# A change to a kernel

A Trainium2 kernel in raw Bass. Each change is traced through the code before it is run; then its result is given, and at the end why.

## The inputs

From the reference program:

~~~python
kernel_name = 'mk_seq_postln_d2_jaxref_r8_3eb1c5'
~~~

The reference program's inputs, by name, type and shape:

~~~text
L0_attn_x: float32 [16, 256, 128]
L0_attn_norm_scale: float32 [128]
L0_attn_wq: float32 [128, 16, 64]
L0_attn_wk: float32 [128, 16, 64]
L0_attn_wv: float32 [128, 16, 64]
L0_attn_w_out: float32 [16, 64, 128]
L0_attn_b_out: float32 [128]
L0_ffn_router_w: float32 [128, 8]
L0_ffn_router_b: float32 [8]
L0_ffn_sw1: float32 [128, 256]
L0_ffn_sb1: float32 [256]
L0_ffn_sw2: float32 [256, 128]
L0_ffn_sb2: float32 [128]
L0_ffn_rw1: float32 [8, 128, 256]
L0_ffn_rb1: float32 [8, 256]
L0_ffn_rw2: float32 [8, 256, 128]
L0_ffn_rb2: float32 [8, 128]
L1_attn_Wqkv: float32 [384, 128]
L1_attn_Wproj: float32 [128, 128]
L1_attn_bproj: float32 [128]
L1_ffn_router_w: float32 [8, 128]
L1_ffn_w1: float32 [8, 512, 128]
L1_ffn_w2: float32 [8, 128, 512]
~~~

## The kernel

This version passes the check below. Parts that the changes do not touch are left out, as marked.

~~~python
import concourse.bass as bass
from concourse import mybir
from contextlib import ExitStack
F32 = mybir.dt.float32
ALU = mybir.AluOpType
ACT = mybir.ActivationFunctionType
AX = mybir.AxisListType
P = 128
ROWS, S, D = 16, 256, 128
NT = S // P
H, DH = 16, 64
HP = H // 2
E = 8
HID0, HID1 = 256, 512
M0, M1 = HID0 // P, HID1 // P
# ... lines 16 to 80 stand in the diff
def count_units(it):
    seen = {k: 0 for k in BANKS}
    for units in [PRE] + [pe_units(i) for i in range(it)]:
        for _, bank in units:
            seen[bank] += 1
    return seen
class Iteration:
    def __init__(self, it, step, banks):
        self.it, self.step, self.banks = it, step, banks
        self.a, self.b, self.c = it < ROWS, 1 <= it <= ROWS, 2 <= it <= ROWS + 1
        self.next = it < ROWS - 1
        seen, self.nth = count_units(it), {}
        self.per = {k: 0 for k in BANKS}
        for name, bank in pe_units(it):
# ... lines 95 to 97 left out
    def at(self, lag, per, k):
        return (self.it - lag) * per + k + self.step * per
    def fill(self, name, before=0):
        bank, n = self.nth[name]
        return self.banks[bank][1], n - before + self.step * self.per[bank]
    def drain(self, name, before=0):
        bank, n = self.nth[name]
        return self.banks[bank][2], n - before + self.step * self.per[bank]
    def bank(self, name):
        return self.banks[self.nth[name][0]][0]
class Before(Iteration):
    def __init__(self, banks):
        self.it, self.step, self.banks = -1, 0, banks
        self.a = self.b = self.c = False
        self.next = True
        self.nth, self.per = {"HT": ("A0", 1)}, {k: 0 for k in BANKS}
def transformer_blocks(nc, x_in, norm_scale, wq_in, wk_in, wv_in, wo_in, b_out_in,
# ... lines 115 to 117 left out
    with ctx:
        def sb(name, *shape):
            return ctx.enter_context(nc.sbuf_tensor(name, list(shape), F32))
        def sem(name):
            return ctx.enter_context(nc.semaphore(name))
        wq, wk, wv = (sb(n, P, H * DH) for n in ("wq", "wk", "wv"))
        wo = sb("wo", P, HP, D)
        nscale = sb("nscale", P, 1)
        b_out = sb("b_out", P, 1, D)
        bproj = sb("bproj", P, 1, D)
        router0 = sb("router0", P, E)
        router0_b = sb("router0_b", P, 1, E)
        router1 = sb("router1", P, E)
        up0 = sb("up0", P, E + 1, HID0)
        up0_b = sb("up0_b", P, E + 1, M0)
        down0 = sb("down0", P, E + 1, M0, D)
        down0_b = sb("down0_b", E + 1, D)
        wqkv1 = sb("wqkv1", P, 3 * D)
        wproj = sb("wproj", P, D)
        up1 = sb("up1", P, E, HID1)
        down1 = sb("down1", P, E, M1, D)
        ident = sb("ident", P, P)
        minus_half, ln_eps, rms_eps, one_over_d = (sb(n, P, NT) for n in ("minus_half", "ln_eps", "rms_eps", "one_over_d"))
        x_row = sb("x_row", P, NT, D)
        x_plus = sb("x_plus", P, NT, D)
        squares = sb("squares", P, NT, D)
        sum_sq = sb("sum_sq", P, NT)
        mean_sq = sb("mean_sq", P, NT)
        rms_inv = sb("rms_inv", P, NT)
        h_row = sb("h_row", P, NT, D)
        hT = sb("hT", P, S)
# ... lines 149 to 155 stand in the diff
        oT = sb("oT", P, HP, S)
        y1 = sb("y1", P, NT, D)
        x1 = sb("x1", P, NT, D)
        x1T = sb("x1T", P, S)
        hid0 = sb("hid0", P, E + 1, M0, S)
        y2 = sb("y2", P, NT, D)
        x2 = sb("x2", P, NT, D)
# ... lines 163 to 173 stand in the diff
        aoT = sb("aoT", P, S)
        y3 = sb("y3", P, NT, D)
        x3 = sb("x3", P, NT, D)
        x3T = sb("x3T", P, S)
        hid1 = sb("hid1", P, E, M1, S)
        y4 = sb("y4", P, NT, D)
        x4 = sb("x4", P, NT, D)
        logits = [sb(f"logits{i}", P, NT, E) for i in range(2)]
        top8 = [sb(f"top8_{i}", P, NT, 8) for i in range(2)]
        top2 = [sb(f"top2_{i}", P, NT, 8) for i in range(2)]
        marked = [sb(f"marked{i}", P, NT, E) for i in range(2)]
        shifted = [sb(f"shifted{i}", P, NT, E) for i in range(2)]
        rexp = [sb(f"rexp{i}", P, NT, E) for i in range(2)]
        rsum = [sb(f"rsum{i}", P, NT) for i in range(2)]
        gates = [sb(f"gates{i}", P, NT, E + 1) for i in range(2)]
        gates0T = sb("gates0T", E + 1, S)
# ... lines 190 to 193 left out
        banks = {}
        for n in BANKS:
            t = ctx.enter_context(nc.psum_tensor(f"bank_{n}", [P, 512], F32))
            banks[n] = (t, sem(f"filled_{n}"), sem(f"drained_{n}"))
        w_loaded = sem("w_loaded")
        consts_ready = sem("consts_ready")
        wq_scaled = sem("wq_scaled")
        x_loaded = sem("x_loaded")
        sq_ready = sem("sq_ready")
        rms_ready = sem("rms_ready")
        h_ready = sem("h_ready")
        xplus_ready = sem("xplus_ready")
        max_ready = sem("max_ready")
        stats_ready = [sem(f"stats_ready{i}") for i in range(4)]
        std_ready = [sem(f"std_ready{i}") for i in range(4)]
        ln_ready = [sem(f"ln_ready{i}") for i in range(4)]
        shifted_ready = [sem(f"shifted_ready{i}") for i in range(2)]
        rexp_ready = [sem(f"rexp_ready{i}") for i in range(2)]
        gates_ready = sem("gates_ready")
# ... lines 213 to 218 stand in the diff
        def run(eng, body, before=None):
            if before:
                before(Before(banks))
            for it in range(FIRST):
                body(Iteration(it, 0, banks))
            with eng.Fori(0, LAST - FIRST + 1) as step:
                body(Iteration(FIRST, step, banks))
            for it in range(LAST + 1, ROWS + 2):
# ... lines 227 to 232 stand in the diff
        def _(sp):
            def load(dst, src):
                sp.dma_start(dst, src).then_inc(w_loaded, 16)
                n_loads[0] += 16
            def load_x(row):
                sp.dma_start(x_row[:], x_in[row, :, :].rearrange("(t p) d -> p t d", p=P)).then_inc(x_loaded, 16)
            def replicate(src, n):
                return bass.AP(src.tensor, src.offset, [[0, P], [1, n]])
            load_x(0)
            sp.dma_start(nscale[:], norm_scale.rearrange("(p a) -> p a", a=1)).then_inc(stored, 16)
            for dst, src in ((wv, wv_in), (wq, wq_in), (wk, wk_in)):
                load(dst[:], src.rearrange("d h e -> d (h e)"))
            load(wo[:], wo_in.rearrange("h e d -> (h e) d").rearrange("(s p) d -> p s d", p=P))
            load(b_out[:, 0, :], replicate(b_out_in, D))
            load(bproj[:, 0, :], replicate(bproj_in, D))
            load(router0_b[:, 0, :], replicate(router0_b_in, E))
            load(router0[:], router0_in)
            load(router1[:], router1_in)
            load(up0[:, 0:E, :], rw1_in.rearrange("e d h -> d e h"))
            load(up0[:, E, :], sw1_in)
            load(up0_b[:, 0:E, :], rb1_in)
            load(up0_b[:, E, :], sb1_in)
            load(down0[:, 0:E, :, :].rearrange("p e k d -> p (e k) d"), rw2_in.rearrange("e h d -> (e h) d").rearrange("(k p) d -> p k d", p=P))
            load(down0[:, E, :, :], sw2_in.rearrange("(k p) d -> p k d", p=P))
            load(down0_b[0:E, :], rb2_in)
            load(down0_b[E:E + 1, :], sb2_in.rearrange("(a d) -> a d", a=1))
# ... lines 259 to 262 left out
            def body(v):
                if v.next:
                    sp.wait_ge(h_ready, v.at(0, 1, 1))
                    sp.wait_ge(xplus_ready, v.at(0, 1, 1))
                    load_x(v.it + 1 + v.step)
                if v.c:
                    sp.wait_ge(ln_ready[3], v.at(2, 1, 1))
                    sp.dma_start(out[v.it - 2 + v.step, :, :].rearrange("(t p) d -> p t d", p=P), x4[:]).then_inc(stored, 16)
            run(sp, body)
            sp.wait_ge(stored, 16 * (ROWS + 1))
        @block.gpsimd
        def _(pool):
            g = nc.gpsimd
            g.memset(ident[:], 0.0).then_inc(consts_ready, 1)
            pool.wait_ge(consts_ready, 1)
            g.affine_select(out=ident[:], in_=ident[:], compare_op=ALU.not_equal, fill=1.0, base=0,
# ... lines 279 to 281 left out
            for i in range(2):
                g.memset(top2[i][:], -3.0e38)
                g.memset(gates[i][:, :, E:E + 1], 1.0)
            g.memset(ln_eps[:], LN_EPS)
            g.memset(rms_eps[:], RMS_EPS)
            g.memset(one_over_d[:], 1.0 / D).then_inc(consts_ready, 1)
            pool.wait_ge(consts_ready, 2)
            pool.wait_ge(w_loaded, n_loads[0])
            def inverse_std(v, i, lag):
                pool.wait_ge(stats_ready[i], v.at(lag, 1, 1))
                settled(pool, g.tensor_tensor(var_eps[i][:], mv[i][:, :, 1], ln_eps[:], ALU.add))
                g.tensor_tensor(std_inv[i][:], var_eps[i][:], minus_half[:], ALU.pow).then_inc(std_ready[i], 1)
            def rms(v):
                pool.wait_ge(sq_ready, v.at(-1, 1, 1))
                settled(pool, g.tensor_tensor(mean_sq[:], sum_sq[:], one_over_d[:], ALU.mult))
                settled(pool, g.tensor_tensor(mean_sq[:], mean_sq[:], rms_eps[:], ALU.add))
                g.tensor_tensor(rms_inv[:], mean_sq[:], minus_half[:], ALU.pow).then_inc(rms_ready, 1)
            def plus(v):
                pool.wait_ge(x_loaded, v.at(-1, 16, 16))
# ... lines 301 to 325 stand in the diff
            def before(v):
                rms(v)
                plus(v)
            run(pool, body, before)
        @block.scalar
        def _(act):
            sc = nc.scalar
            act.wait_ge(w_loaded, n_loads[0])
            act.wait_ge(consts_ready, 2)
            sc.activation(wq[:], wq[:], ACT.Copy, scale=float(DH) ** -0.5).then_inc(wq_scaled, 1)
            def squares_of(v):
                act.wait_ge(x_loaded, v.at(-1, 16, 16))
                for t in range(NT):
                    ins = sc.activation(squares[:, t, :], x_row[:, t, :], ACT.Square, accum_out=sum_sq[:, t:t + 1])
                ins.then_inc(sq_ready, 1)
            def copy_out(v, name, dst, src):
                act.wait_ge(*v.fill(name))
                sc.activation(dst, src, ACT.Copy).then_inc(v.drain(name)[0], 1)
            def v_out(v, n):
                t, half = n // 2, n % 2
                copy_out(v, f"V{n}", v_aug[:, t, half * 8:half * 8 + 8, 0:DH],
                         v.bank(f"V{n}")[:, :].rearrange("p (h e) -> p h e", e=DH))
            def qk_out(v, s):
                copy_out(v, f"QK{s}", qk[:, s % 2], v.bank(f"QK{s}")[:, :].rearrange("p (a n) -> p a n", a=2))
# ... lines 350 to 356 stand in the diff
                copy_out(v, f"T{h}", probsT[:, h % 2], v.bank(f"T{h}")[:, :].rearrange("p (k q) -> p k q", k=NT))
            def router_exp(v, i):
                lag = i + 1
# ... lines 360 to 366 stand in the diff
                for m in range(M0):
                    ins = sc.activation(hid0[:, u, m, :], v.bank(f"U0_{u}")[:, m * S:(m + 1) * S], ACT.Gelu,
                                        bias=up0_b[:, u, m:m + 1])
                ins.then_inc(v.drain(f"U0_{u}")[0], 1)
            def gelu1(v, u):
                act.wait_ge(*v.fill(f"U1_{u}"))
# ... lines 373 to 423 stand in the diff
            ve = nc.vector
            dve.wait_ge(w_loaded, n_loads[0])
            dve.wait_ge(stored, 16)
            dve.wait_ge(consts_ready, 2)
            def head_max(v, h):
# ... lines 429 to 437 stand in the diff
                settled(dve, ve.reciprocal(row_inv[:], o[:, :, DH]))
                ve.tensor_tensor(o_row[:, s % 2].rearrange("p t j e -> p (t j) e"), o[:, :, 0:DH],
                                 row_inv[:].rearrange("p (n a) -> p n a", a=1).broadcast_to([P, NT * 2, DH]),
                                 ALU.mult).then_inc(v.drain(f"O{s}")[0], 1)
            def ln_stats(v, i, y, lag):
                for t in range(NT):
                    settled(dve, ve.bn_stats(stats[i][:, t, :], y[:, t, :]))
                for t in range(NT):
                    ins = ve.bn_aggr(mv[i][:, t, :], stats[i][:, t, :])
                ins.then_inc(stats_ready[i], 1)
            def ln_apply(v, i, y, dst, lag):
                dve.wait_ge(std_ready[i], v.at(lag, 1, 1))
                for t in range(NT):
                    ins = ve.tensor_scalar(dst[:, t, :], y[:, t, :], mv[i][:, t, 0:1], std_inv[i][:, t:t + 1],
                                           ALU.subtract, ALU.mult)
                ins.then_inc(ln_ready[i], 1)
            def route(v, i):
                for t in range(NT):
                    settled(dve, ve.max(top8[i][:, t, :], logits[i][:, t, :]))
                settled(dve, ve.tensor_copy(top2[i][:, :, 0:2], top8[i][:, :, 0:2]))
                for t in range(NT):
                    settled(dve, ve.match_replace(marked[i][:, t, :], top2[i][:, t, :], logits[i][:, t, :], -3.0e38))
                ve.tensor_tensor(shifted[i][:], logits[i][:], top8[i][:, :, 0:1].broadcast_to([P, NT, E]),
                                 ALU.subtract).then_inc(shifted_ready[i], 1)
                settled(dve, ve.tensor_tensor(marked[i][:], marked[i][:], logits[i][:], ALU.not_equal))
            def gate(v, i, lag):
                dve.wait_ge(rexp_ready[i], v.at(lag, 1, 1))
                settled(dve, ve.reduce_sum(rsum[i][:], rexp[i][:], AX.X))
                settled(dve, ve.reciprocal(rsum[i][:], rsum[i][:]))
                settled(dve, ve.tensor_tensor(marked[i][:], marked[i][:], rexp[i][:], ALU.mult))
                ins = ve.tensor_tensor(gates[i][:, :, 0:E], marked[i][:], rsum[i][:].rearrange("p (t a) -> p t a", a=1).broadcast_to([P, NT, E]),
                                       ALU.mult)
# ... lines 470 to 502 stand in the diff
            def input_norm(v):
                dve.wait_ge(rms_ready, v.at(-1, 1, 1))
                dve.wait_ge(x_loaded, v.at(-1, 16, 16))
                for t in range(NT):
                    ins = ve.tensor_scalar(h_row[:, t, :], x_row[:, t, :], rms_inv[:, t:t + 1], None, ALU.mult)
# ... lines 508 to 589 stand in the diff
                    input_norm(v)
            run(dve, body, input_norm)
        @block.tensor
        def _(pe):
            te = nc.tensor
            pe.wait_ge(consts_ready, 2)
            pe.wait_ge(w_loaded, n_loads[0])
            pe.wait_ge(wq_scaled, 1)
            def tokens(t):
                return slice(t * P, (t + 1) * P)
            def transpose_row(bank, src):
                for t in range(NT):
                    ins = te.transpose(bank[0:src.shape[2], tokens(t)], src[:, t, :], ident[:])
                return ins
            def wait_drained(v, name, source):
                if v.nth[source][0] != v.nth[name][0]:
                    pe.wait_ge(*v.drain(source))
            def unit(v, name):
# ... lines 608 to 617 stand in the diff
                    h = int(name[1:])
                    s, r = h // 2, slice(h % 2 * DH, h % 2 * DH + DH)
                    wait_drained(v, name, f"QK{s}")
                    for t in range(NT):
                        ins = te.matmul(bank[:, t * S:(t + 1) * S], qk[r, s % 2, 0, tokens(t)], qk[r, s % 2, 1, :], start=True, stop=True)
                    return ins
                if name[0] == "T":
                    h = int(name[1:])
# ... lines 626 to 632 stand in the diff
                    wait_drained(v, name, f"O{s}")
                    return transpose_row(bank, o_row[:, s % 2].rearrange("p t j e -> p t (j e)"))
                if name == "OUT":
                    wait_drained(v, name, f"OT{HP - 1}")
                    for t in range(NT):
                        for s in range(HP):
                            ins = te.matmul(bank[:, tokens(t)], oT[:, s, tokens(t)], wo[:, s, :], start=s == 0, stop=s == HP - 1)
# ... lines 640 to 645 stand in the diff
                        for t in range(NT):
                            col = (t * 2 + j) * (DH + 1)
                            for k in range(NT):
                                ins = te.matmul(bank[:, col:col + DH + 1], probsT[:, j, k, tokens(t)], v_aug[:, k, h, :],
                                                start=k == 0, stop=k == NT - 1)
                    return ins
                if name == "X1T":
                    pe.wait_ge(ln_ready[0], v.at(0, 1, 1))
                    return transpose_row(bank, x1)
                if name == "X2T":
                    pe.wait_ge(ln_ready[1], v.at(1, 1, 1))
                    return transpose_row(bank, x2)
                if name == "X3T":
                    pe.wait_ge(ln_ready[2], v.at(1, 1, 1))
                    return transpose_row(bank, x3)
                if name == "HT":
                    pe.wait_ge(h_ready, v.at(-1, 1, 1))
                    return transpose_row(bank, h_row)
                if name in ("R0", "R1"):
                    xT, w = ((x1T, router0), (x3T, router1))[int(name[1])]
                    wait_drained(v, name, "X1T" if name == "R0" else "X3T")
                    for t in range(NT):
                        ins = te.matmul(bank[:, t * E:(t + 1) * E], xT[:, tokens(t)], w[:], start=True, stop=True)
                    return ins
                if name == "WT0":
                    pe.wait_ge(gates_ready, v.at(1, 1, 1))
                    return transpose_row(bank, gates[0])
                if name[:3] == "U0_":
                    e = int(name[3:])
                    for m in range(M0):
                        ins = te.matmul(bank[:, m * S:(m + 1) * S], up0[:, e, tokens(m)], x1T[:], start=True, stop=True)
                    return ins
                if name[:3] == "U1_":
                    u = int(name[3:])
                    for m in range(2):
                        ins = te.matmul(bank[:, m * S:(m + 1) * S], up1[:, u // 2, tokens(u % 2 * 2 + m)], x3T[:], start=True, stop=True)
                    return ins
                if name == "D0base":
                    wait_drained(v, name, "WT0")
                    for t in range(NT):
                        for k in range(M0):
# ... lines 687 to 696 stand in the diff
                                                down[:, e, k, :], start=k == 0, stop=k == m - 1)
                    return ins
                if name in ("LQ0", "LQ1"):
                    t = int(name[2])
                    wait_drained(v, name, "X2T")
                    return te.matmul(bank[:, 0:3 * D], x2T[:, tokens(t)], wqkv1[:], start=True, stop=True)
                if name == "AOT":
                    pe.wait_ge(ao_ready, v.at(1, NT, NT))
                    return transpose_row(bank, ao[:].rearrange("p t h d -> p t (h d)"))
                assert name == "PROJ"
                wait_drained(v, name, "AOT")
                for t in range(NT):
                    ins = te.matmul(bank[:, tokens(t)], aoT[:, tokens(t)], wproj[:], start=True, stop=True)
                return ins
            def drained_ht(v):
                if v.it == 0:
                    return banks["A0"][2], 1
                bank, n = Iteration(v.it - 1, v.step, banks).nth["HT"]
                return banks[bank][2], n + v.step * v.per[bank]
            def body(v):
                for name, bank in (pe_units(v.it) if v.it >= 0 else PRE):
                    free, count = v.drain(name, before=1)
                    if v.it > 0 or count:
                        pe.wait_ge(free, count)
                    unit(v, name).then_inc(v.fill(name)[0], 1)
# ... lines 722 to 747 left out
~~~

## The check

Each version is built for the chip and then run in the instruction-level simulator with its race detector on. The run must end, and the outputs must be finite and agree with the reference within bounds. A version can fail by a data race, a semaphore race, a deadlock, NaN or inf, wrong values, a read of memory that it has not written, or a refusal by the build. The simulator fills memory that was never written with NaN and refuses most reads of bytes that still belong to an earlier tile.

## Change 1, to the kernel above

~~~diff
--- before.py
+++ after.py
@@ -16,65 +16,48 @@
 NH1, DH1 = 16, 8
 LN_EPS, RMS_EPS = 1e-5, 1e-6
 FIRST, LAST = 2, ROWS - 2
-def slot_fill(it, s):
+FILL_B = {(0, 0): ["WT0"], (0, 1): ["D0p0", "D0p1"], (1, 0): ["D0p2"], (1, 1): ["D0p3", "D0base"],
+          (2, 1): ["X2T"], (3, 0): ["LQ0", "LQ1"]}
+FILL_C = {(2, 0): ["D1e0"], (2, 1): ["D1e1"], (3, 1): ["D1e2"], (4, 0): ["D1e3"], (5, 0): ["D1e4"],
+          (6, 0): ["D1e5"]}
+def fill_units(it, s, place):
     b, c = 1 <= it <= ROWS, 2 <= it <= ROWS + 1
-    out = []
-    if b:
-        out += {0: ["D0base", "D0p0", "D0p1"], 1: ["D0p2", "D0p3"], 2: ["X2T"], 3: ["LQ0", "LQ1"],
-                6: [], 7: ["AOT", "PROJ"]}.get(s, [])
-    if c:
-        out += {3: ["D1p0"], 4: ["D1p1"], 5: ["D1p2"], 6: ["D1p3"]}.get(s, [])
-    return out
+    return (FILL_B.get((s, place), []) if b else []) + (FILL_C.get((s, place), []) if c else [])
 def pe_units(it):
     a, b, c, nxt = it < ROWS, 1 <= it <= ROWS, 2 <= it <= ROWS + 1, it < ROWS - 1
     order = []
-    turn = {"A": 0, "F": 0, "G": 0}
-    def put(name, ring):
-        banks = {"A": ["A0", "A1"], "F": ["F0", "F1"], "G": ["F0", "F1", "T0", "T1"]}.get(ring, [ring])
-        order.append((name, banks[turn.get(ring, 0) % len(banks)]))
-        if ring in turn:
-            turn[ring] += 1
-    if a:
-        for n in ["V0", "V1", "V2", "V3", "QK0", "QK1"]:
-            put(n, "A")
-        put("S0", "S0")
-        put("S1", "S1")
-    if b:
-        put("WT0", "F")
+    rings = {"A": ["A0", "A1"], "F": ["F0", "F1"], "G": ["F0", "F1", "T0", "T1"]}
+    turn = {k: 0 for k in rings}
+    def put(ring, *names, on=True):
+        for name in names if on else ():
+            banks = rings.get(ring, [ring])
+            order.append((name, banks[turn.get(ring, 0) % len(banks)]))
+            if ring in turn:
+                turn[ring] += 1
+    put("A", "QK0", on=a)
+    put("S0", "S0", on=a)
+    put("S1", "S1", on=a)
+    put("A", "QK1", "V0", "V1", "V2", "V3", on=a)
     for s in range(HP):
-        if a:
-            put(f"T{2 * s}", "T0")
-            put(f"T{2 * s + 1}", "T1")
-            if s + 2 < HP:
-                put(f"QK{s + 2}", "A")
-            if s + 1 < HP:
-                put(f"S{2 * s + 2}", "S0")
-                put(f"S{2 * s + 3}", "S1")
-        for n in slot_fill(it, s):
-            put(n, "F")
-        if a:
-            put(f"O{s}", "A")
-            if s:
-                put(f"OT{s - 1}", "A")
-    if a:
-        put(f"OT{HP - 1}", "A")
-        put("OUT", "A")
-    if b:
-        put("X3T", "F")
-        put("R1", "F")
-        for u in range(8):
-            put(f"U1_{u}", "G")
-    if a:
-        put("X1T", "A")
-        put("R0", "A")
-    if b:
-        for u in range(8, 2 * E):
-            put(f"U1_{u}", "G")
-    if a:
-        for u in range(E + 1):
-            put(f"U0_{u}", "G")
-    if nxt:
-        put("HT", "A")
+        put("S0", f"S{2 * s + 2}", on=a and s + 1 < HP)
+        put("S1", f"S{2 * s + 3}", on=a and s + 1 < HP)
+        put("A", f"O{s - 1}", on=a and s >= 1)
+        put("A", f"OT{s - 2}", on=a and s >= 2)
+        put("F", *fill_units(it, s, 0))
+        put("T0", f"T{2 * s}", on=a)
+        put("T1", f"T{2 * s + 1}", on=a)
+        put("A", f"QK{s + 2}", on=a and s + 2 < HP)
+        put("F", *fill_units(it, s, 1))
+    put("A", f"O{HP - 1}", f"OT{HP - 2}", on=a)
+    put("F", "D1e6", on=c)
+    put("A", f"OT{HP - 1}", "OUT", on=a)
+    put("F", "D1e7", on=c)
+    put("F", "AOT", "PROJ", on=b)
+    put("A", "X1T", "R0", on=a)
+    put("G", *[f"U0_{u}" for u in range(E + 1)], on=a)
+    put("F", "X3T", "R1", on=b)
+    put("G", *[f"U1_{u}" for u in range(2 * E)], on=b)
+    put("A", "HT", on=nxt)
     return order
 PRE = [("HT", "A0")]
 BANKS = ["S0", "S1", "T0", "T1", "A0", "A1", "F0", "F1"]
@@ -149,7 +132,7 @@
         v_aug = sb("v_aug", P, NT, H, DH + 1)
         qk = sb("qk", P, 2, 2, S)
         neg_max = sb("neg_max", P, H, NT)
-        probs = sb("probs", P, 2, NT, S)
+        probs = sb("probs", P, 2, 2, NT, S)
         probsT = sb("probsT", P, 2, NT, S)
         row_inv = sb("row_inv", P, NT * 2)
         o_row = sb("o_row", P, 2, NT, 2, DH)
@@ -163,11 +146,11 @@
         x2_plus = sb("x2_plus", P, NT, D)
         x2T = sb("x2T", P, S)
         qkv1 = sb("qkv1", P, NT, NH1, 3, DH1)
-        prod = sb("prod", P, NH1, NH1, DH1)
+        prod = sb("prod", P, NT, NH1, NH1, DH1)
         score1 = sb("score1", P, NT, NH1, NH1)
         max1 = sb("max1", P, NH1)
         exp1 = sb("exp1", P, NT, NH1, NH1)
-        pv1 = sb("pv1", P, NT, NH1, DH1, NH1)
+        pv1 = prod[:].rearrange("p t h (d x) c -> p t h d (x c)", d=DH1)
         sum1 = sb("sum1", P, NH1)
         inv1 = sb("inv1", P, NH1)
         ao = sb("ao", P, NT, NH1, DH1)
@@ -213,6 +196,7 @@
         x2plus_ready = sem("x2plus_ready")
         score_ready = sem("score_ready")
         exp1_ready = sem("exp1_ready")
+        prod_ready = sem("prod_ready")
         pv1_ready = sem("pv1_ready")
         ao_ready = sem("ao_ready")
         stored = sem("stored")
@@ -227,6 +211,10 @@
                 body(Iteration(it, 0, banks))
         def settled(eng, step):
             eng.drain()
+        def head_pairs(t, hs):
+            full = [P, hs.stop - hs.start, NH1, DH1]
+            return (qkv1[:, t, hs, 0, :].rearrange("p h (a d) -> p h a d", a=1).broadcast_to(full),
+                    qkv1[:, t, :, 1, :].rearrange("p (a g) d -> p a g d", a=1).broadcast_to(full))
         n_loads = [0]
         block = ctx.enter_context(nc.Block())
         @block.sync
@@ -301,25 +289,35 @@
                 if v.a:
                     pool.wait_ge(*v.drain("OUT"))
                 g.tensor_tensor(x_plus[:], x_row[:], b_out[:, 0:1, :].broadcast_to([P, NT, D]), ALU.add).then_inc(xplus_ready, 1)
+            def head_product(v):
+                pool.wait_ge(*v.drain("LQ0"))
+                for half in range(2):
+                    hs = slice(half * 8, half * 8 + 8)
+                    q, k = head_pairs(0, hs)
+                    ins = g.tensor_tensor(prod[:, 0, hs], q, k, ALU.mult)
+                ins.then_inc(prod_ready, 1)
+            def value_product(v, t):
+                pool.wait_ge(exp1_ready, v.at(1, NT, NT - t))
+                for half in range(2):
+                    hs = slice(half * 8, half * 8 + 8)
+                    ins = g.tensor_tensor(
+                        pv1[:, t, hs], exp1[:, t, hs].rearrange("p h (a g) -> p h a g", a=1).broadcast_to([P, 8, DH1, NH1]),
+                        qkv1[:, t, :, 2, :].rearrange("p g (a d) -> p a d g", a=1).broadcast_to([P, 8, DH1, NH1]), ALU.mult)
+                ins.then_inc(pv1_ready, 1)
             def body(v):
                 if v.b:
                     inverse_std(v, 1, 1)
                     pool.wait_ge(ln_ready[1], v.at(1, 1, 1))
                     g.tensor_tensor(x2_plus[:], x2[:], bproj[:, 0:1, :].broadcast_to([P, NT, D]), ALU.add).then_inc(x2plus_ready, 1)
-                    for t in range(NT):
-                        pool.wait_ge(exp1_ready, v.at(1, NT, t + 1))
-                        for half in range(2):
-                            hs = slice(half * 8, half * 8 + 8)
-                            ins = g.tensor_tensor(
-                                pv1[:, t, hs], exp1[:, t, hs].rearrange("p h (a g) -> p h a g", a=1).broadcast_to([P, 8, DH1, NH1]),
-                                qkv1[:, t, :, 2, :].rearrange("p g (a d) -> p a d g", a=1).broadcast_to([P, 8, DH1, NH1]), ALU.mult)
-                        ins.then_inc(pv1_ready, 1)
+                    head_product(v)
+                    value_product(v, 1)
+                    value_product(v, 0)
+                if v.a:
+                    inverse_std(v, 0, 0)
                 if v.c:
                     inverse_std(v, 3, 2)
                 if v.b:
                     inverse_std(v, 2, 1)
-                if v.a:
-                    inverse_std(v, 0, 0)
                 if v.next:
                     rms(v)
                     plus(v)
@@ -350,7 +348,7 @@
             def softmax_exp(v, h):
                 act.wait_ge(max_ready, v.at(0, H, h + 1))
                 for t in range(NT):
-                    ins = sc.activation(probs[:, h % 2, t, :], v.bank(f"S{h}")[:, t * S:(t + 1) * S], ACT.Exp,
+                    ins = sc.activation(probs[:, h // 2 % 2, h % 2, t, :], v.bank(f"S{h}")[:, t * S:(t + 1) * S], ACT.Exp,
                                         bias=neg_max[:, h, t:t + 1])
                 ins.then_inc(v.drain(f"S{h}")[0], 1)
             def probsT_out(v, h):
@@ -360,7 +358,7 @@
                 act.wait_ge(shifted_ready[i], v.at(lag, 1, 1))
                 sc.activation(rexp[i][:], shifted[i][:], ACT.Exp).then_inc(rexp_ready[i], 1)
             def head_exp(v, t):
-                act.wait_ge(score_ready, v.at(1, NT, t + 1))
+                act.wait_ge(score_ready, v.at(1, NT, NT - t))
                 sc.activation(exp1[:, t], score1[:, t], ACT.Exp, scale=1.0 / 8.0).then_inc(exp1_ready, 1)
             def gelu0(v, u):
                 act.wait_ge(*v.fill(f"U0_{u}"))
@@ -373,51 +371,55 @@
                 e, m = u // 2, u % 2 * 2
                 sc.activation(hid1[:, e, m:m + 2, :], v.bank(f"U1_{u}")[:, :].rearrange("p (m n) -> p m n", m=2),
                               ACT.Gelu).then_inc(v.drain(f"U1_{u}")[0], 1)
+            def fill_out(v, s, place):
+                for name in fill_units(v.it, s, place):
+                    if name == "X2T":
+                        copy_out(v, name, x2T[:], v.bank(name)[:, 0:S])
+                    if name in ("LQ0", "LQ1"):
+                        copy_out(v, name, qkv1[:, int(name[2])].rearrange("p h c d -> p (h c d)"), v.bank(name)[:, 0:3 * D])
             def body(v):
+                if v.a:
+                    qk_out(v, 0)
                 if v.b:
                     router_exp(v, 0)
                 if v.c:
                     router_exp(v, 1)
                 if v.a:
+                    softmax_exp(v, 0)
+                    softmax_exp(v, 1)
+                    qk_out(v, 1)
                     for n in range(4):
                         v_out(v, n)
-                    qk_out(v, 0)
-                    qk_out(v, 1)
-                    softmax_exp(v, 0)
-                    softmax_exp(v, 1)
                 for s in range(HP):
+                    if v.a and s + 1 < HP:
+                        softmax_exp(v, 2 * s + 2)
+                        softmax_exp(v, 2 * s + 3)
+                    if v.a and s >= 2:
+                        copy_out(v, f"OT{s - 2}", oT[:, s - 2, :], v.bank(f"OT{s - 2}")[:, 0:S])
+                    fill_out(v, s, 0)
+                    if v.b and s == 4:
+                        head_exp(v, 1)
+                    if v.b and s == 5:
+                        head_exp(v, 0)
                     if v.a:
+                        probsT_out(v, 2 * s)
                         probsT_out(v, 2 * s + 1)
                         if s + 2 < HP:
                             qk_out(v, s + 2)
-                        if s + 1 < HP:
-                            softmax_exp(v, 2 * s + 2)
-                            softmax_exp(v, 2 * s + 3)
-                    if v.b:
-                        if s == 2:
-                            copy_out(v, "X2T", x2T[:], v.bank("X2T")[:, 0:S])
-                        if s == 3:
-                            for t in range(NT):
-                                copy_out(v, f"LQ{t}", qkv1[:, t].rearrange("p h c d -> p (h c d)"), v.bank(f"LQ{t}")[:, 0:3 * D])
-                        if s == 4:
-                            head_exp(v, 0)
-                        if s == 5:
-                            head_exp(v, 1)
-                        if s == 7:
-                            copy_out(v, "AOT", aoT[:], v.bank("AOT")[:, 0:S])
-                    if v.a and s:
-                        copy_out(v, f"OT{s - 1}", oT[:, s - 1, :], v.bank(f"OT{s - 1}")[:, 0:S])
-                if v.a:
-                    copy_out(v, f"OT{HP - 1}", oT[:, HP - 1, :], v.bank(f"OT{HP - 1}")[:, 0:S])
-                if v.b:
-                    copy_out(v, "X3T", x3T[:], v.bank("X3T")[:, 0:S])
+                    fill_out(v, s, 1)
+                if v.a:
+                    for s in (HP - 2, HP - 1):
+                        copy_out(v, f"OT{s}", oT[:, s, :], v.bank(f"OT{s}")[:, 0:S])
+                if v.b:
+                    copy_out(v, "AOT", aoT[:], v.bank("AOT")[:, 0:S])
+                if v.a:
+                    for u in range(E + 1):
+                        gelu0(v, u)
+                if v.next:
+                    squares_of(v)
+                if v.b:
                     for u in range(2 * E):
                         gelu1(v, u)
-                if v.next:
-                    squares_of(v)
-                if v.a:
-                    for u in range(E + 1):
-                        gelu0(v, u)
             run(act, body, squares_of)
         @block.vector
         def _(dve):
@@ -429,9 +431,6 @@
                 dve.wait_ge(*v.fill(f"S{h}"))
                 ve.tensor_reduce(neg_max[:, h, :], v.bank(f"S{h}")[:, :].rearrange("p (t k) -> p t k", t=NT),
                                  AX.X, ALU.max, negate=True).then_inc(max_ready, 1)
-            def probsT_out(v, h):
-                dve.wait_ge(*v.fill(f"T{h}"))
-                ve.tensor_copy(probsT[:, h % 2], v.bank(f"T{h}")[:, :].rearrange("p (k q) -> p k q", k=NT)).then_inc(v.drain(f"T{h}")[0], 1)
             def o_out(v, s):
                 dve.wait_ge(*v.fill(f"O{s}"))
                 o = v.bank(f"O{s}")[:, 0:NT * 2 * (DH + 1)].rearrange("p (n e) -> p n e", e=DH + 1)
@@ -470,33 +469,33 @@
                 if i == 0:
                     ins.then_inc(gates_ready, 1)
                 settled(dve, ins)
-            def mix(v, name, i, pair, acc, first):
+            def mix(v, name, i, experts, acc, first):
                 dve.wait_ge(*v.fill(name))
-                y = v.bank(name)[:, :].rearrange("p (j t d) -> p j t d", j=2, t=NT)
-                for j in range(2):
+                y = v.bank(name)[:, 0:len(experts) * NT * D].rearrange("p (j t d) -> p j t d", j=len(experts), t=NT)
+                for j, e in enumerate(experts):
+                    src = first if e == 0 else acc
                     for t in range(NT):
-                        e = 2 * pair + j
-                        src = first if first is not None and j == 0 else acc
                         ins = ve.scalar_tensor_tensor(acc[:, t, :], y[:, j, t, :], gates[i][:, t, e:e + 1], src[:, t, :],
                                                       ALU.mult, ALU.add)
-                        if j == 1 and t == NT - 1:
-                            ins.then_inc(v.drain(name)[0], 1)
-                        settled(dve, ins)
+                    if e == experts[-1]:
+                        ins.then_inc(v.drain(name)[0], 1)
+                    settled(dve, ins)
+            def head_product(v):
+                dve.wait_ge(*v.drain("LQ1"))
+                q, k = head_pairs(1, slice(0, NH1))
+                settled(dve, ve.tensor_tensor(prod[:, 1], q, k, ALU.mult))
             def head_scores(v, t):
-                dve.wait_ge(*v.drain(f"LQ{t}"))
-                full = [P, NH1, NH1, DH1]
-                q = qkv1[:, t, :, 0, :].rearrange("p h (a d) -> p h a d", a=1).broadcast_to(full)
-                k = qkv1[:, t, :, 1, :].rearrange("p (a g) d -> p a g d", a=1).broadcast_to(full)
-                settled(dve, ve.tensor_tensor(prod[:], q, k, ALU.mult))
-                settled(dve, ve.reduce_sum(score1[:, t], prod[:], AX.X))
+                if t == 0:
+                    dve.wait_ge(prod_ready, v.at(1, 1, 1))
+                settled(dve, ve.reduce_sum(score1[:, t], prod[:, t], AX.X))
                 settled(dve, ve.reduce_max(max1[:], score1[:, t], AX.X))
                 ve.tensor_tensor(score1[:, t], score1[:, t], max1[:].rearrange("p (h a) -> p h a", a=1).broadcast_to([P, NH1, NH1]),
                                  ALU.subtract).then_inc(score_ready, 1)
             def head_mix(v, t):
-                dve.wait_ge(exp1_ready, v.at(1, NT, t + 1))
+                dve.wait_ge(exp1_ready, v.at(1, NT, NT - t))
                 settled(dve, ve.reduce_sum(sum1[:], exp1[:, t], AX.X))
                 settled(dve, ve.reciprocal(inv1[:], sum1[:]))
-                dve.wait_ge(pv1_ready, v.at(1, NT, t + 1))
+                dve.wait_ge(pv1_ready, v.at(1, NT, NT - t))
                 settled(dve, ve.reduce_sum(ao[:, t], pv1[:, t], AX.X))
                 ve.tensor_tensor(ao[:, t], ao[:, t], inv1[:].rearrange("p (h a) -> p h a", a=1).broadcast_to([P, NH1, DH1]),
                                  ALU.mult).then_inc(ao_ready, 1)
@@ -508,82 +507,89 @@
                 ins.then_inc(h_ready, 1)
                 dve.wait_ge(*v.fill("HT"))
                 ve.tensor_scalar(hT[:], v.bank("HT")[:, 0:S], nscale[:, 0:1], None, ALU.mult).then_inc(v.drain("HT")[0], 1)
+            def residual(v, name, y, x):
+                dve.wait_ge(*v.fill(name))
+                ve.tensor_tensor(y[:], v.bank(name)[:, 0:NT * D].rearrange("p (t d) -> p t d", t=NT),
+                                 x[:], ALU.add).then_inc(v.drain(name)[0], 1)
+                dve.drain()
+            def transposed_out(v, name, xT):
+                dve.wait_ge(*v.fill(name))
+                ve.tensor_copy(xT[:], v.bank(name)[:, 0:S]).then_inc(v.drain(name)[0], 1)
+            def fill_out(v, s, place):
+                for name in fill_units(v.it, s, place):
+                    if name == "WT0":
+                        dve.wait_ge(*v.fill("WT0"))
+                        ve.tensor_copy(gates0T[:], v.bank("WT0")[0:E + 1, 0:S]).then_inc(v.drain("WT0")[0], 1)
+                    if name[:3] == "D0p":
+                        p = int(name[3:])
+                        mix(v, name, 0, (2 * p, 2 * p + 1), y2, x1)
+                    if name == "D0base":
+                        residual(v, name, y2, y2)
+                        ln_stats(v, 1, y2, 1)
+                    if name[:3] == "D1e":
+                        mix(v, name, 1, (int(name[3:]),), y4, x3)
             def body(v):
                 if v.b:
                     gate(v, 0, 1)
-                    dve.wait_ge(*v.fill("WT0"))
-                    ve.tensor_copy(gates0T[:], v.bank("WT0")[0:E + 1, 0:S]).then_inc(v.drain("WT0")[0], 1)
+                if v.a:
+                    head_max(v, 0)
+                    head_max(v, 1)
                 if v.c:
                     gate(v, 1, 2)
-                if v.a:
-                    head_max(v, 0)
-                    head_max(v, 1)
                 for s in range(HP):
-                    if v.a:
-                        probsT_out(v, 2 * s)
-                        if s + 1 < HP:
-                            head_max(v, 2 * s + 2)
-                            head_max(v, 2 * s + 3)
+                    if v.a and s + 1 < HP:
+                        head_max(v, 2 * s + 2)
+                        head_max(v, 2 * s + 3)
+                    if v.a and s >= 1:
+                        o_out(v, s - 1)
+                    if v.b and s == 2:
+                        ln_apply(v, 1, y2, x2, 1)
+                    fill_out(v, s, 0)
                     if v.b:
-                        if s == 0:
-                            dve.wait_ge(*v.fill("D0base"))
-                            ve.tensor_tensor(y2[:], v.bank("D0base")[:, 0:NT * D].rearrange("p (t d) -> p t d", t=NT),
-                                             x1[:], ALU.add).then_inc(v.drain("D0base")[0], 1)
-                            dve.drain()
-                            mix(v, "D0p0", 0, 0, y2, None)
-                            mix(v, "D0p1", 0, 1, y2, None)
-                        if s == 1:
-                            mix(v, "D0p2", 0, 2, y2, None)
-                            mix(v, "D0p3", 0, 3, y2, None)
-                            ln_stats(v, 1, y2, 1)
-                            ln_apply(v, 1, y2, x2, 1)
                         if s == 3:
+                            head_product(v)
+                        if s == 5:
                             head_scores(v, 0)
-                        if s == 4:
-                            head_scores(v, 1)
-                        if s == 5:
-                            head_mix(v, 0)
-                        if s == 6:
+                        if s == 7:
                             head_mix(v, 1)
-                    if v.c:
-                        if s >= 3 and s < 7:
-                            mix(v, f"D1p{s - 3}", 1, s - 3, y4, x3 if s == 3 else None)
-                        if s == 7:
-                            ln_stats(v, 3, y4, 2)
-                    if v.b and s == 7:
-                        dve.wait_ge(*v.fill("PROJ"))
-                        dve.wait_ge(x2plus_ready, v.at(1, 1, 1))
-                        ve.tensor_tensor(y3[:], v.bank("PROJ")[:, 0:NT * D].rearrange("p (t d) -> p t d", t=NT),
-                                         x2_plus[:], ALU.add).then_inc(v.drain("PROJ")[0], 1)
-                        dve.drain()
-                        ln_stats(v, 2, y3, 1)
-                    if v.a:
-                        o_out(v, s)
-                if v.b:
-                    ln_apply(v, 2, y3, x3, 1)
+                    fill_out(v, s, 1)
+                    if v.b and s == 3:
+                        head_scores(v, 1)
+                if v.a:
+                    o_out(v, HP - 1)
                 if v.c:
-                    dve.wait_ge(stored, v.at(2, 16, 16))
-                    ln_apply(v, 3, y4, x4, 2)
-                if v.a:
-                    dve.wait_ge(*v.fill("OUT"))
-                    dve.wait_ge(xplus_ready, v.at(0, 1, 1))
-                    ve.tensor_tensor(y1[:], v.bank("OUT")[:, 0:NT * D].rearrange("p (t d) -> p t d", t=NT),
-                                     x_plus[:], ALU.add).then_inc(v.drain("OUT")[0], 1)
-                    dve.drain()
+                    mix(v, "D1e6", 1, (6,), y4, x3)
+                if v.a:
+                    residual(v, "OUT", y1, x_plus)
                     ln_stats(v, 0, y1, 0)
+                if v.c:
+                    mix(v, "D1e7", 1, (7,), y4, x3)
+                    ln_stats(v, 3, y4, 2)
+                if v.b:
+                    head_mix(v, 0)
+                if v.a:
                     ln_apply(v, 0, y1, x1, 0)
                 if v.b:
-                    dve.wait_ge(*v.fill("R1"))
-                    ve.tensor_copy(logits[1][:], v.bank("R1")[:, 0:NT * E].rearrange("p (t e) -> p t e", t=NT)).then_inc(v.drain("R1")[0], 1)
-                if v.a:
-                    dve.wait_ge(*v.fill("X1T"))
-                    ve.tensor_copy(x1T[:], v.bank("X1T")[:, 0:S]).then_inc(v.drain("X1T")[0], 1)
+                    dve.wait_ge(x2plus_ready, v.at(1, 1, 1))
+                    residual(v, "PROJ", y3, x2_plus)
+                    ln_stats(v, 2, y3, 1)
+                if v.a:
+                    transposed_out(v, "X1T", x1T)
                     dve.wait_ge(*v.fill("R0"))
                     ve.tensor_tensor(logits[0][:], v.bank("R0")[:, 0:NT * E].rearrange("p (t e) -> p t e", t=NT),
                                      router0_b[:, 0:1, :].broadcast_to([P, NT, E]), ALU.add).then_inc(v.drain("R0")[0], 1)
                     dve.drain()
+                if v.c:
+                    dve.wait_ge(stored, v.at(2, 16, 16))
+                    ln_apply(v, 3, y4, x4, 2)
+                if v.b:
+                    ln_apply(v, 2, y3, x3, 1)
+                if v.a:
                     route(v, 0)
                 if v.b:
+                    transposed_out(v, "X3T", x3T)
+                    dve.wait_ge(*v.fill("R1"))
+                    ve.tensor_copy(logits[1][:], v.bank("R1")[:, 0:NT * E].rearrange("p (t e) -> p t e", t=NT)).then_inc(v.drain("R1")[0], 1)
                     dve.drain()
                     route(v, 1)
                 if v.next:
@@ -608,10 +614,11 @@
                 bank = v.bank(name)
                 if name[0] == "V":
                     n = int(name[1:])
-                    pe.wait_ge(*drained_ht(v))
                     return te.matmul(bank[:, :], hT[:, tokens(n // 2)], wv[:, n % 2 * 512:n % 2 * 512 + 512], start=True, stop=True)
                 if name[:2] == "QK":
                     s = int(name[2:])
+                    if s == 0:
+                        pe.wait_ge(*drained_ht(v))
                     te.matmul(bank[:, 0:S], wq[:, tokens(s)], hT[:], start=True, stop=True)
                     return te.matmul(bank[:, S:2 * S], wk[:, tokens(s)], hT[:], start=True, stop=True)
                 if name[0] == "S":
@@ -626,7 +633,7 @@
                     pe.wait_ge(*v.drain(f"S{h}"))
                     for k in range(NT):
                         for t in range(NT):
-                            ins = te.transpose(bank[:, k * S + t * P:k * S + (t + 1) * P], probs[:, h % 2, t, tokens(k)], ident[:])
+                            ins = te.transpose(bank[:, k * S + t * P:k * S + (t + 1) * P], probs[:, h // 2 % 2, h % 2, t, tokens(k)], ident[:])
                     return ins
                 if name[:2] == "OT":
                     s = int(name[2:])
@@ -640,6 +647,9 @@
                     return ins
                 if name[0] == "O":
                     s = int(name[1:])
+                    if s == 0:
+                        for n in range(2, 4):
+                            wait_drained(v, name, f"V{n}")
                     for j in range(2):
                         h = 2 * s + j
                         wait_drained(v, name, f"T{h}")
@@ -687,10 +697,10 @@
                             te.matmul(bank[:, tokens(t)], hid0[:, E, k, tokens(t)], down0[:, E, k, :], start=k == 0, stop=False)
                         ins = te.matmul(bank[:, tokens(t)], gates0T[:, tokens(t)], down0_b[:], start=False, stop=True)
                     return ins
-                if name[:3] in ("D0p", "D1p"):
-                    hid, down, m = ((hid0, down0, M0), (hid1, down1, M1))[int(name[1])]
-                    for j in range(2):
-                        e = 2 * int(name[3:]) + j
+                if name[:3] in ("D0p", "D1e"):
+                    hid, down, m, n = ((hid0, down0, M0, 2), (hid1, down1, M1, 1))[int(name[1])]
+                    for j in range(n):
+                        e = n * int(name[3:]) + j
                         for t in range(NT):
                             for k in range(m):
                                 ins = te.matmul(bank[:, (j * NT + t) * P:(j * NT + t + 1) * P], hid[:, e, k, tokens(t)],
~~~

### Trace

1. Hunks, in order.
   - `pe_units` is rewritten over `FILL_B`, `FILL_C` and `fill_units`. The unit order on PE changes, as does the bank ring order; D1 goes from four pairs to eight single experts.
   - `probs` gains a dimension, `prod` gains NT, `pv1` becomes a view of `prod`, and the semaphore `prod_ready` and helper `head_pairs` are new.
   - Pool: `head_product` for tile 0, `value_product` for t=1 then t=0, and `inverse_std` 0 moved ahead of 3 and 2.
   - ACT: new order, all of `probsT_out`, the `head_exp` order is 1 then 0, and gelu0 comes before gelu1.
   - DVE: `mix` by expert list, `residual`, `transposed_out`, `fill_out`; `D0base` is now added last.
   - PE: `drained_ht` is waited at QK0 only, O0 waits V2 and V3, and `D1e` matmuls appear.

2. SBUF space. `prod` goes from 8 to 16 KiB per partition, `pv1` frees 16 KiB, `probs` goes from 4 to 8 KiB. The net is minus 4 KiB.

3. A ring in a steady trip: QK0 A0, QK1 A1, V0 A0, V1 A1, V2 A0, V3 A1, QK2 A0, O0 A1, QK3 A0, O1 A1, OT0 A0, and so on, to X1T A1, R0 A0, HT A1. That is 32 units. Does QK0 see hT? It runs `pe.wait_ge(*drained_ht(v))`, and V0 to V3 follow it on PE. Does O0 see all of `v_aug`? V2 waits for V0's drain and V3 for V1's through `before=1`, while V2 and V3 are waited explicitly. Both hold.

4. `probs`. Head 4 writes slot (0,0), last read by T0. ACT runs `probsT_out(v, 0)` in s=0 (waiting for T0's fill) and `softmax_exp(v, 4)` in s=1. The next trip's heads 0 and 1 overwrite slots read by T12 and T13, already copied out. Closed by ACT's own order.

5. `qk` and `probsT`. QK2's copy overwrites slot 0, read by S0 and S1, which PE issued before QK2; the Trainium skill's TensorE page says matmuls complete in program order. QK3 overwrites the slot of S2 and S3, issued in s=0. T2's copy overwrites `probsT[:, 0]`, read by O0, issued before T2. No conflict.

6. F ring in a steady trip: WT0 F0, D0p0 F1, D0p1 F0, D0p2 F1, D0p3 F0, D0base F1, D1e0 F0, X2T F1, D1e1 F0, LQ0 F1, LQ1 F0, D1e2 F1. Who orders `hid0` before D0p0? WT0 waits for F0's last user. In trip 1 that is U0_8; later it is U1_15 (G turn 24, F0), whose gelu follows all gelu0 on ACT. In trip 17 there is no WT0. D1e0 waits for U1_12 and D1e1 for U1_13; D1e2 waits for D1e0's drain by DVE, which follows `gate(v, 1, 2)`, which follows ACT's `router_exp`, issued after every gelu1. Expert 7 is therefore covered.

7. `mix`. D0p0 takes `src = first` with e=0, so y2 = x1 + g0·y; the rest accumulate, and `residual(v, name, y2, y2)` adds the base. The sum is the same. D1e0 starts from x3, not yet overwritten in that trip. `settled` stands between experts, and the two t instructions touch different halves. The bank view is 512 columns for D0 and 256 for D1.

8. The `prod`/`pv1` alias. (d x) = 16 with d=8, x=2; x steps 8 over c=8, so (x c) merges to 16 contiguous elements. Pool's `pv1[:, 0]` write waits for exp1_ready at its second count, which follows `head_scores(v, 0)`'s drained reduction. `pv1[:, 1]` waits for the first count, after `head_scores(v, 1)`. The next trip's `head_product` follows `ln_ready[1]`, issued on DVE after `head_mix(v, 0)`. The orders 1 then 0 agree on DVE, ACT and Pool through `NT - t`. Pool operands are SBUF only.

9. Could the queues deadlock? In s=5 ACT waits in `head_exp(v, 0)` for DVE's `head_scores(v, 0)`. That needs prod_ready (LQ0, s=3), D1e4's fill and O4, which needs T8 and T9 drained in ACT's s=4. At the tail, DVE `head_mix(v, 0)` needs Pool `value_product(v, 0)`, ahead of `inverse_std(v, 0, 0)` in Pool. PE order AOT, PROJ, X1T matches DVE. No cycle appears.

10. Removed waits. The old OUT block had `dve.wait_ge(*v.fill("OUT"))` and then `dve.wait_ge(xplus_ready, v.at(0, 1, 1))`. The new one is `residual(v, "OUT", y1, x_plus)`, which waits only for the fill. The PROJ call keeps its explicit `x2plus_ready` wait; OUT has no counterpart. Is `x_plus`, written by Pool in `plus`, still ordered before this DVE read?

11. Trips 1 and later. Pool's `plus` of trip it-1 comes before `inverse_std(v, 1, 1)` of trip it, which contains a drain and then increments `std_ready[1]`. DVE waits for it in `ln_apply(v, 1, ...)` at s=2, before OUT. Those trips are ordered through b.

12. Trip 0. b and c are false. Pool's `before` runs `rms(v)`, whose last instruction increments rms_ready, and only then `plus(v)`, which writes `x_plus` and increments xplus_ready to 1. DVE's `input_norm` waits for rms_ready, issued before that write. DVE then runs `head_max`, `o_out` and `residual(OUT)`, waiting only on PE fills. Its first std_ready wait, `ln_apply(v, 0, ...)`, comes after the read.

13. Could the OUT fill carry the order indirectly? PE before OUT in trip 0 waits for consts_ready, w_loaded, wq_scaled, h_ready and bank drains by ACT and DVE. ACT before OUT waits for weights, constants, x_loaded 16, fills and max_ready. Only SP waits for xplus_ready, before `load_x(1)`; ACT's wait for x_loaded 32 stands in `squares_of`, after gelu0, downstream of OUT. No path leads from Pool's `x_plus` write to DVE's read. The left-out lines 259-262 sit in SP's section and 722-747 after PE's body; neither printed neighbourhood suggests a DVE wait there.

14. Weighing. The bank rotation, aliasing and queue order all close. The unordered pair is `x_plus` written by Pool and read by DVE in trip 0. In time Pool would very probably finish first, so values would be right, but a happens-before detector should report it. The forecast is a data race at the first OUT residual.

Verdict before the run: it fails with a data race (chance of passing: 12 in 100).

### Result

The version failed with a data race.

~~~text
RaceCondition: Single-core race (core 0)
READ(x_plus) without proper synchronization with prior op WRITE(x_plus) which is Pool instruction #20, but this READ is only synchronized with Pool instructions through #19.
Prior Instruction I-137 :  PL TensorTensor wait:S[x_loaded]>=16 out=[dt.float32@x_plus_set:[[256, 128], [1, 256]]] in=[dt.float32@x_row_set:[[256, 128], [1, 256]], dt.float32@b_out_set:[[128, 128], [0, 2], [1, 128]]] op=AluOpType.add  update:S[xplus_ready]++1
Current Instruction I-1294 : DVE TensorTensor wait:S[filled_A0]>=16 out=[dt.float32@y1_set:[[256, 128], [1, 256]]] in=[dt.float32@bank_A0_set:[[512, 128], [1, 256]], dt.float32@x_plus_set:[[256, 128], [1, 256]]] op=AluOpType.add  update:S[drained_A0]++1
~~~

## Trying a fix

Steps 10 and 12 found it: Pool instruction #20 writes `x_plus` and raises `xplus_ready`, while DVE's OUT read waits only for `filled_A0` and is synchronized through #19. The repair restores DVE's `xplus_ready` wait, as PROJ keeps `x2plus_ready`; no other printed `residual` call lacks one that it needs.

~~~diff
--- before.py
+++ after.py
@@ -561,4 +561,5 @@
                     mix(v, "D1e6", 1, (6,), y4, x3)
                 if v.a:
+                    dve.wait_ge(xplus_ready, v.at(0, 1, 1))
                     residual(v, "OUT", y1, x_plus)
                     ln_stats(v, 0, y1, 0)
~~~

Trip `it` waits for count `it + 1`: `before` supplies 1 and each body with `v.next` adds one, so the count belongs to this row's `x_plus`. Pool cannot raise the next count before `drain("OUT")`, which follows the DVE read. The write needs nothing from this trip's DVE work, so no cycle arises. The remaining risk is a second fault hidden by this one in the new order of banks or reused tiles; the printed uses appear ordered. Chance of passing: 86 in 100.

The patched version passed the check.

The patched version passed, which confirms that the restored wait closes the race on `x_plus` for the check; it was not run on a chip. The patch cures the fault and keeps every other part of the change. From trip 1 on it repeats an order that step 11 already derives. Calling `plus(v)` before `rms(v)` would also place the write ahead of `rms_ready`, but that was not run.

## Why change 1 failed

The rule comes from the Trainium skill's overview page: the engines run in parallel, and only semaphores order them. A fill count from PE therefore orders DVE after Pool's write only if something that PE waited for leads back to that write. Before the change, `dve.wait_ge(xplus_ready, v.at(0, 1, 1))` in the OUT block gave the order directly.

On a chip nothing enforces this order either, and a late Pool would give `y1` stale bytes. Pool very likely finishes far earlier, but that is timing (not run).

The trace in hindsight. The forecast was right. Step 10 found the dropped wait, and steps 12 and 13 decided it by showing that trip 0 has no other path.

Step 3 is false in one detail: O0 and V3 share bank A1, so `wait_drained` emits no wait for V3, and only V2 gets the explicit one. V3 is covered by O0's own `before=1` wait, so its conclusion stands. The recount agrees on 32 A-ring units, U1_15 at G turn 24 on F0, and minus 4 KiB of SBUF.

Step 13 rested partly on left-out lines 259-262 and 722-747; the message settles that no unseen wait orders the pair. The patched version, which adds only the restored wait, settles the doubts closed in steps 3 to 9 for the check, not for a chip. Step 11's order for later trips is not tested separately, since the restored wait covers every trip.

To carry over. When repeated blocks are folded into a helper, list every wait of each old block and find it again in the helper or at the call. For a missing one, look for another path in every trip, above all in the first, where the waits of later pipeline stages do not exist yet.
